# A change to a kernel

A Trainium2 kernel in raw Bass. Each change is traced through the code before it is run; then its result is given, and at the end why.

## The inputs

From the reference program:

~~~python
kernel_name = 'mk_gnn_resnorm_d1_gnn_r32_f2cac2'
_drawn_inputs = setup_inputs
def setup_inputs(seed: int=0):
    np.random.seed(seed)
    _w = jnp.asarray
    def _rec_inputs():
        import jax
        import jax.numpy as jnp
        _gk = jax.random.key(seed)
        x = -0.000202 + 1 * jax.random.normal(jax.random.fold_in(_gk, 1), (50000, 256), jnp.float32)
        src = jax.random.randint(jax.random.fold_in(_gk, 2), (50000,), 0, 50000, jnp.int32)
        dst = jnp.minimum((50000 * jax.random.uniform(jax.random.fold_in(_gk, 3), (50000,)) ** 2.0).astype(jnp.int32), 49999)
        _o = jnp.argsort(dst, stable=True)
        src = src[_o]
        dst = dst[_o]
        edge_attr_64 = -5.3897e-05 + 0.999841 * jax.random.normal(jax.random.fold_in(_gk, 12), (50000, 64), jnp.float32)
        edge_weight1 = jax.random.uniform(jax.random.fold_in(_gk, 13), (50000, 1), jnp.float32, 0.0, 0.999998)
        return (x, src, dst, edge_attr_64, edge_weight1)
    x, src, dst, edge_attr_64, edge_weight1 = _rec_inputs()
    def _L0_gnn_setup():
        import jax, jax.numpy as jnp
        import numpy as np
        LOG2 = float(np.log(2.0))
        def ssp(x):
            return jax.nn.softplus(x) - LOG2
        N_ATOMS, N_EDGES, N_HF, N_RBF = (25000, 12500, 256, 64)
        key = jax.random.key(seed)
        ks = jax.random.split(key, 16)
        s = 1.0 / np.sqrt(N_HF)
        sr = 1.0 / np.sqrt(N_RBF)
        return {'x': jax.random.normal(ks[0], (N_ATOMS, N_HF), jnp.float32), 'rbf': jax.random.normal(ks[1], (N_EDGES, N_RBF), jnp.float32), 'dist_cut': jax.random.uniform(ks[2], (N_EDGES, 1), jnp.float32), 'idx_i': jax.random.randint(ks[3], (N_EDGES,), 0, N_ATOMS), 'idx_j': jax.random.randint(ks[4], (N_EDGES,), 0, N_ATOMS), 'W_in2f': jax.random.normal(ks[5], (N_HF, N_HF), jnp.float32) * s, 'Wf1': jax.random.normal(ks[6], (N_RBF, N_HF), jnp.float32) * sr, 'bf1': jnp.zeros((N_HF,), jnp.float32), 'Wf2': jax.random.normal(ks[7], (N_HF, N_HF), jnp.float32) * s, 'bf2': jnp.zeros((N_HF,), jnp.float32), 'Wo1': jax.random.normal(ks[8], (N_HF, N_HF), jnp.float32) * s, 'bo1': jnp.zeros((N_HF,), jnp.float32), 'Wo2': jax.random.normal(ks[9], (N_HF, N_HF), jnp.float32) * s, 'bo2': jnp.zeros((N_HF,), jnp.float32)}
    _L0_gnn_all = _L0_gnn_setup()
    _L0_gnn_in = {k: v for k, v in _L0_gnn_all.items() if k in ('W_in2f', 'Wf1', 'bf1', 'Wf2', 'bf2', 'Wo1', 'bo1', 'Wo2', 'bo2')}
    del _L0_gnn_all
    return {'x': x, 'src': src, 'dst': dst, 'edge_attr_64': edge_attr_64, 'edge_weight1': edge_weight1, 'L0_gnn_W_in2f': _L0_gnn_in['W_in2f'], 'L0_gnn_Wf1': _L0_gnn_in['Wf1'], 'L0_gnn_bf1': _L0_gnn_in['bf1'], 'L0_gnn_Wf2': _L0_gnn_in['Wf2'], 'L0_gnn_bf2': _L0_gnn_in['bf2'], 'L0_gnn_Wo1': _L0_gnn_in['Wo1'], 'L0_gnn_bo1': _L0_gnn_in['bo1'], 'L0_gnn_Wo2': _L0_gnn_in['Wo2'], 'L0_gnn_bo2': _L0_gnn_in['bo2']}
def setup_inputs(seed=0):
    import zlib
    import numpy as np
    out = dict(_drawn_inputs(seed))
    spreads = {'L0_gnn_bf1': (0.0, 0.8),
     'L0_gnn_bf2': (0.0, 0.509),
     'L0_gnn_bo1': (0.0, 0.336),
     'L0_gnn_bo2': (0.0, 0.1)}
    factors = {}
    for name, (base, spread) in spreads.items():
        noise = np.random.default_rng([zlib.crc32(name.encode()), seed]).standard_normal(out[name].shape)
        drawn = base * np.exp(spread * noise) if base else spread * noise
        out[name] = jnp.asarray(drawn.astype(out[name].dtype))
    for name, factor in factors.items():
        out[name] = (out[name] * factor).astype(out[name].dtype)
    return out
~~~

## The kernel

This version passes the check below. Parts that the changes do not touch are left out, as marked.

~~~python
from contextlib import ExitStack
import concourse.bass as bass
from concourse import mybir
ALU = mybir.AluOpType
ACT = mybir.ActivationFunctionType
F32 = mybir.dt.float32
F32R = mybir.dt.float32r
I32 = mybir.dt.int32
P = 128
R = 4
RING = 8
EARLY = 22
LOG2 = 0.6931471805599453
EXP_CAP = 40.0
EPS = 1e-5
class Group:
    def __init__(self, number, parity, nth, rows):
        self.n, self.par, self.nth, self.rows = number, parity, nth, rows
        self.p = rows // R
        early = isinstance(number, int) and number < EARLY
        self.slot = number % RING if early else parity
        self.last = number - (RING if early else 2)
def wait(eng, sem, value):
    if isinstance(value, int) and value <= 0:
        return
    eng.wait_ge(sem, value)
def build(nc, t, out):
    N, D = t["x"].shape
    E = t["src"].shape[0]
    A = t["edge_attr_64"].shape[1]
    H = D // P
    ROWS = R * P
    assert D == 2 * P and 2 * A == P and E == N and E % R == 0
    G = -(-E // ROWS)
    TAIL = E - (G - 1) * ROWS
    def group(n):
        return Group(n, n % 2, n // 2 + 1, ROWS if n < G - 1 else TAIL)
    def run(eng, *stages, peel=0, start=0):
        lags = [lag for _, lag in stages]
        first = max(max(lags) + 2, peel, start)
        first += (G - 1 - first) % 2
        rounds = (G - 1 - first) // 2
        def straight(steps):
            for s in steps:
                for stage, lag in stages:
                    if 0 <= s - lag < G:
                        stage(group(s - lag))
        straight(range(start, first))
        with eng.Fori(0, rounds) as i:
            for u in range(2):
                for stage, lag in stages:
                    k = first + u - lag
                    stage(Group(i * 2 + k, k % 2, i + (k // 2 + 1), ROWS))
        straight(range(first + 2 * rounds, G + max(lags)))
    acc = nc.dram_tensor("acc", [N + 2 * P, D], F32, kind="Internal").ap()
    with ExitStack() as ctx:
        def sb(name, shape, dt=F32):
            return ctx.enter_context(nc.sbuf_tensor(name, shape, dt))
        def sem(name):
            return ctx.enter_context(nc.semaphore(name))
        bank = [ctx.enter_context(nc.psum_tensor(f"bank{i}", [P, 512], F32)) for i in range(8)]
        ident = sb("ident", [P, P])
        before = sb("before", [P, 3, P])
        ones = sb("ones", [2, P])
        ones_r = sb("ones_r", [2, P], F32R)
        w_in, wf2, wo1, wo2 = (sb(n, [P, H, D]) for n in ("w_in", "wf2", "wo1", "wo2"))
        w_in_h, w_in_l, wf2_h, wf2_l, wo1_h, wo1_l = (
            sb(n, [P, H, D], F32R) for n in ("w_in_h", "w_in_l", "wf2_h", "wf2_l", "wo1_h", "wo1_l"))
        wf1 = sb("wf1", [P, D])
        wf1_h = sb("wf1_h", [P, D], F32R)
        wf1_hl = sb("wf1_hl", [P, D], F32R)
        bf1, bf2, bo1 = (sb(n, [P, H]) for n in ("bf1", "bf2", "bo1"))
        neg_bf1 = sb("neg_bf1", [P, H])
        bo1_less = sb("bo1_less", [P, H])
        bf1_two = sb("bf1_two", [P, H, 2])
        bias_w = sb("bias_w", [P, H])
        bo2 = sb("bo2", [2, D])
        bo2_h, bo2_l = sb("bo2_h", [2, D], F32R), sb("bo2_l", [2, D], F32R)
# ... lines 79 to 85 left out
        half = sb("half", [P, 1])
        neg_half = sb("neg_half", [P, R])
        CLEAR = 2
# ... lines 89 to 96 left out
        absz, expz, lnz, ssp = (sb(n, [P, H, 512]) for n in ("absz", "expz", "lnz", "ssp"))
        ssp_h, ssp_l = (sb(n, [P, 2, H, R, P], F32R) for n in ("ssp_h", "ssp_l"))
        same = sb("same", [P, 2, 2, 3, P], F32R)
        junk = sb("junk", [P, 2, 3, P])
        earlier = sb("earlier", [P, 2, R])
        move = sb("move", [P, R])
        h_sb, msg = (sb(n, [P, H, 512]) for n in ("h_sb", "msg"))
        msg_h, msg_l = (sb(n, [P, H, R, P], F32R) for n in ("msg_h", "msg_l"))
        m_h, m_l = (sb(n, [P, R, D], F32R) for n in ("m_h", "m_l"))
        y = sb("y", [P, 2, R, D])
        m_in, x_in, res = (sb(n, [P, 2, R, D]) for n in ("m_in", "x_in", "res"))
        capped = absz
        sums = [b[:, u] for b in (y, m_in, x_in, res) for u in range(2)]
        assert len(sums) == RING
        normed = y
        ssp2 = sb("ssp2", [P, 2, H, R, P])
        squares = msg
        total, neg_mean, square, veps, rstd = (sb(n, [P, 2, R]) for n in ("total", "neg_mean", "square", "veps", "rstd"))
        dve_own = sem("dve_own")
        const_in = sem("const_in")
        rows_in = sem("rows_in")
        rows_zero = sem("rows_zero")
        zeros_made = sem("zeros_made")
        rows_cast = sem("rows_cast")
# ... lines 121 to 130 left out
        added = sem("added")
# ... lines 132 to 144 left out
        msg_sb = sem("msg_sb")
        msgh_sb, msgl_sb = sem("msgh_sb"), sem("msgl_sb")
        m_ps = sem("m_ps")
        mh_sb, ml_sb = sem("mh_sb"), sem("ml_sb")
        y_ps, y_sb = sem("y_ps"), sem("y_sb")
        pool_step, sp_step = sem("pool_step"), sem("sp_step")
        m_got = [sem(f"m_got{u}") for u in range(2)]
        x_got = [sem(f"x_got{u}") for u in range(2)]
        mt_ps = sem("mt_ps")
        cap2, exp2, ln2, ssp2_sb = (sem(n) for n in ("cap2", "exp2", "ln2", "ssp2_sb"))
        o_ps = sem("o_ps")
        res_sb, mean_sb = sem("res_sb"), sem("mean_sb")
        square_sb = sem("square_sb")
        veps_sb = sem("veps_sb")
        rstd_sb, norm_sb = sem("rstd_sb"), sem("norm_sb")
        stored = [sem(f"stored{u}") for u in range(2)]
        SCATTERS_FROM = 9
        CAUGHT_UP = EARLY + 7
        assert (CAUGHT_UP - SCATTERS_FROM) * 5 // 2 >= (CAUGHT_UP - 6) * 2 + 1
        block = ctx.enter_context(nc.Block())
        CONSTS = 13
        CLEARS = N // P // CLEAR
        CLEARS_A_STEP = 20
        assert N // P % CLEAR == 0
        def rows_of(ap, g):
            return ap[bass.ds(g.n * ROWS, g.rows)]
        def col(table, r, g):
            return table[0:g.p, r, bass.ds(g.n, 1)]
        @block.sync
        def _(sp):
# ... lines 175 to 179 left out
            for k in range(2):
                sp.dma_start(wf1[k * A:(k + 1) * A, :], t["L0_gnn_Wf1"]).then_inc(const_in, 16)
            for w, name in ((w_in, "L0_gnn_W_in2f"), (wf2, "L0_gnn_Wf2"), (wo1, "L0_gnn_Wo1"), (wo2, "L0_gnn_Wo2")):
                sp.dma_start(w[:], t[name].rearrange("(h p) n -> p h n", p=P)).then_inc(const_in, 16)
            for b, name in ((bf1, "L0_gnn_bf1"), (bf2, "L0_gnn_bf2"), (bo1, "L0_gnn_bo1")):
                for h in range(H):
                    sp.dma_start(b[:, h:h + 1], t[name][h * P:(h + 1) * P].rearrange("(p a) -> p a", a=1)).then_inc(const_in, 16)
            sp.dma_start(bo2[:], t["L0_gnn_bo2"].partition_broadcast(2)).then_inc(const_in, 16)
            def load_dst(g):
                wait(sp, xt_ps, (g.n - 1) * 2)
                sp.sem_inc(sp_step, 1)
                sp.dma_start(dst_ix[g.par][0:g.p], rows_of(t["dst"], g).rearrange("(p r) -> p r", r=R)).then_inc(dst_in[g.par], 16)
            def load_attr(g):
                wait(sp, at_ps, g.n - 1)
                sp.sem_inc(sp_step, 1)
                for k in range(2):
                    sp.dma_start(attr[0:g.p, g.par, :, k, :], rows_of(t["edge_attr_64"], g).rearrange("(p r) a -> p r a", r=R)).then_inc(attr_in[g.par], 16)
            def load_src(g):
                wait(sp, same_ready, (g.n - 1) * R)
                sp.sem_inc(sp_step, 1)
                sp.dma_start(srcb[:, g.par, 0:g.rows], rows_of(t["src"], g).partition_broadcast(P)).then_inc(srcb_in[g.par], 16)
            def clear(g):
                if isinstance(g.n, int) and g.n * CLEARS_A_STEP <= CLEARS:
                    for c in range(g.n * CLEARS_A_STEP, min((g.n + 1) * CLEARS_A_STEP, CLEARS)):
                        sp.dma_start(acc[c * CLEAR * P:(c + 1) * CLEAR * P, :].rearrange("(p k) d -> p (k d)", k=CLEAR), zeros[:, 0:CLEAR * D]).then_inc(cleared, 16)
                    if (g.n + 1) * CLEARS_A_STEP > CLEARS:
                        rest = N + 2 * P - CLEARS * CLEAR * P
                        sp.dma_start(acc[CLEARS * CLEAR * P:N + 2 * P, :].rearrange("(p k) d -> p (k d)", k=4), zeros[0:rest // 4, 0:4 * D]).then_inc(cleared, 16)
            sp.wait_ge(zeros_made, 1)
            run(sp, (load_dst, 0), (load_attr, 0), (load_src, 2), (clear, 0), peel=CLEARS // CLEARS_A_STEP + 1)
            sp.wait_ge(added, 16 * R * G)
            def fetch_m(g):
                wait(sp, mt_ps, (g.n - 1) * H)
                sp.sem_inc(sp_step, 1)
                sp.dma_start(m_in[0:g.p, g.par].rearrange("p r d -> p (r d)"), rows_of(acc, g).rearrange("(p r) d -> p (r d)", r=R)).then_inc(m_got[g.par], 16)
            def fetch_x(g):
                wait(sp, res_sb, g.n - 1)
                sp.sem_inc(sp_step, 1)
                sp.dma_start(x_in[0:g.p, g.par].rearrange("p r d -> p (r d)"), rows_of(t["x"], g).rearrange("(p r) d -> p (r d)", r=R)).then_inc(x_got[g.par], 16)
            def store(g):
                wait(sp, norm_sb, g.n + 1)
                sp.sem_inc(sp_step, 1)
                sp.dma_start(rows_of(out, g).rearrange("(p r) d -> p (r d)", r=R), normed[0:g.p, g.par].rearrange("p r d -> p (r d)")).then_inc(stored[g.par], 16)
            run(sp, (fetch_m, 0), (fetch_x, 1), (store, 5))
            for u in range(2):
                sp.wait_ge(stored[u], 16 * len(range(u, G, 2)))
        @block.gpsimd
        def _(pool):
            pool.memset(ident[:], 0.0).then_inc(pool_step, 1)
            pool.memset(before[:], 1.0).then_inc(pool_step, 1)
            pool.memset(neg_half[:], -0.5).then_inc(made, 1)
            pool.memset(half[:], 0.5).then_inc(made, 1)
            pool.memset(ones[:], 1.0).then_inc(made, 1)
            pool.iota(spare_i[:], [[0, 1]], base=N, channel_multiplier=1).then_inc(made, 1)
            pool.wait_ge(pool_step, 2)
            pool.affine_select(out=ident[:], in_=ident[:], compare_op=ALU.not_equal, fill=1.0, base=0,
                               pattern=[[-1, P]], channel_multiplier=1).then_inc(made, 1)
            for k in (0, 2):
                pool.affine_select(out=before[:, k], in_=before[:, k], compare_op=ALU.is_gt, fill=0.0, base=0,
                                   pattern=[[-1, P]], channel_multiplier=1).then_inc(made, 1)
            pool.memset(zeros[:], 0.0).then_inc(zeros_made, 1)
            def gather(r):
                def stage(g):
                    pool.wait_ge(dst_in[g.par], g.nth * 16)
                    wait(pool, xt_ps, (g.n - 1) * 2)
                    pool.sem_inc(pool_step, 1)
                    pool.indirect_dma_start(xg[g.par][r][0:g.p, :], None, t["x"],
                                            bass.IndirectOffsetOnAxis(ap=dst_ix[g.par][0:g.p, r:r + 1], axis=0)).then_inc(xg_in[g.par][r], 16)
                return stage
            def scatter(r):
                def stage(g):
                    if isinstance(g.n, int) and g.n == 0 and r == 0:
                        pool.wait_ge(cleared, 16 * (CLEARS + 1))
                    wait(pool, src_ready, g.n + 1)
                    wait(pool, y_sb, g.n * 2 + r // 2 + 1)
                    if r % 2 == 0:
                        wait(pool, added, (g.n * R + r) * 16)
                    pool.sem_inc(pool_step, 1)
                    pool.indirect_dma_start(acc, bass.IndirectOffsetOnAxis(ap=src_ix[g.slot][r][0:g.p, :], axis=0),
                                            sums[g.slot][0:g.p, r], None, compute_op=ALU.add).then_inc(added, 16)
                return stage
            pairs = 0
            for s in range(CAUGHT_UP):
                pairs_now = max(0, min((s - 5) * 2 + 1, (s + 1 - SCATTERS_FROM) * 5 // 2))
                todo = pairs_now - pairs
                for r in range(R):
                    for pair in range(pairs + r * todo // R, pairs + (r + 1) * todo // R):
                        for k in range(2):
                            scatter(pair % 2 * 2 + k)(group(pair // 2))
                    gather(r)(group(s))
                pairs = pairs_now
            run(pool, (scatter(2), 6), (scatter(3), 6), (gather(0), 0), (gather(1), 0), (scatter(0), 5), (scatter(1), 5),
                (gather(2), 0), (gather(3), 0), start=CAUGHT_UP)
            def norm(g):
                pool.wait_ge(veps_sb, g.n + 1)
                pool.tensor_tensor(rstd[0:g.p, g.par], veps[0:g.p, g.par], neg_half[0:g.p], ALU.pow).then_inc(rstd_sb, 1)
                pool.wait_ge(rstd_sb, g.n + 1)
                if not isinstance(g.n, int) or g.n >= 2:
                    pool.wait_ge(stored[g.par], (g.nth - 1) * 16)
                pool.sem_inc(pool_step, 1)
                for r in range(R):
                    last = pool.tensor_scalar(normed[0:g.p, g.par, r], res[0:g.p, g.par, r], neg_mean[0:g.p, g.par, r:r + 1],
                                              rstd[0:g.p, g.par, r:r + 1], ALU.add, ALU.mult)
                last.then_inc(norm_sb, 1)
            run(pool, (norm, 0))
        @block.tensor
        def _(pe):
            pe.wait_ge(made, 7)
            pe.wait_ge(rows_cast, 1)
            for k in range(2):
                if k == 1:
# ... lines 291 to 305 left out
            def turn_x(q):
                def stage(g):
                    for k in range(2):
                        pe.wait_ge(xg_in[g.par][2 * q + k], g.nth * 16)
                    wait(pe, xl_sb, (g.n - 1) * 2 + q + 1)
                    for h in range(H):
                        for k in range(2):
                            c = (h * 2 + k) * P
                            last = pe.transpose(bank[q][:, c:c + g.p], xg[g.par][2 * q + k][0:g.p, h * P:(h + 1) * P], ident[0:g.p, 0:g.p])
                    last.then_inc(xt_ps, 1)
                return stage
# ... lines 317 to 334 left out
            def h_of(m):
                def stage(g):
                    if m == 0:
                        pe.wait_ge(xl_sb, g.n * 2 + 2)
                    wait(pe, h_kept, g.n * H + m)
                    transposed(m, bank[4][:].rearrange("f (r e) -> f r e", r=R)[:, :, 0:g.p], w_in_h, w_in_l,
                               [x_h[:, g.par, k, :, 0:g.p] for k in range(H)], [x_l[:, g.par, k, :, 0:g.p] for k in range(H)]).then_inc(h_ps, 1)
                return stage
            def w_of(m):
                def stage(g):
                    if m == 0:
                        pe.wait_ge(sspl_sb, g.n * H + H)
                    wait(pe, msg_sb, g.n * H + m)
                    transposed(m, bank[5][:].rearrange("f (r e) -> f r e", r=R)[:, :, 0:g.p], wf2_h, wf2_l,
                               [ssp_h[:, g.par, k, :, 0:g.p] for k in range(H)], [ssp_l[:, g.par, k, :, 0:g.p] for k in range(H)]).then_inc(w_ps, 1)
                return stage
            def out1(q):
                def stage(g):
                    if q == 0:
                        pe.wait_ge(msgl_sb, g.n * H + H)
                    wait(pe, ml_sb, g.n * R + 2 * q)
                    for k in range(2):
                        last = three(bank[6][0:g.p, k * D:(k + 1) * D],
                                     [msg_h[:, h, 2 * q + k, 0:g.p] for h in range(H)], [msg_l[:, h, 2 * q + k, 0:g.p] for h in range(H)],
                                     [wo1_h[:, h] for h in range(H)], [wo1_l[:, h] for h in range(H)])
                    last.then_inc(m_ps, 1)
                return stage
            def summed(q):
                def stage(g):
                    pe.wait_ge(ml_sb, g.n * R + 2 * q + 2)
                    if q == 0:
                        pe.wait_ge(same_ready, g.n * R + R)
                    wait(pe, y_sb, g.n * 2 + q)
                    for k in range(2):
                        o = bank[7][0:g.p, k * D:(k + 1) * D]
                        terms = [(b, m, r) for b, r in (((0, 2 * q), (1, 2 * q + 1)) if k == 0 else ((2, 2 * q + 1),)) for m in (m_h, m_l)]
                        for n, (b, m, r) in enumerate(terms):
                            last = pe.matmul(o, same[0:g.p, g.par, q, b, 0:g.p], m[0:g.p, r], start=n == 0, stop=n == len(terms) - 1)
                    last.then_inc(y_ps, 1)
                return stage
            pe.wait_ge(const_made, 1)
            run(pe, (w_of(1), 2), (turn_a, 0), (summed(0), 3), (h_of(0), 1), (summed(1), 3), (filter1, 0), (turn_x(0), 0),
                (out1(0), 2), (turn_x(1), 0), (w_of(0), 1), (h_of(1), 1), (out1(1), 2))
            def turn2(g):
                pe.wait_ge(m_got[g.par], g.nth * 16)
                wait(pe, ssp2_sb, (g.n - 1) * H)
                for h in range(H):
                    for r in range(R):
                        last = pe.transpose(bank[2 * g.par + h][:, r * P:r * P + g.p], m_in[0:g.p, g.par, r, h * P:(h + 1) * P], ident[0:g.p, 0:g.p])
                    last.then_inc(mt_ps, 1)
            def out2(g):
                pe.wait_ge(ssp2_sb, g.n * H + H)
                wait(pe, res_sb, g.n - 1)
                for q in range(2):
                    for k in range(2):
                        o = bank[4 + 2 * g.par + q][0:g.p, k * D:(k + 1) * D]
                        for h in range(H):
                            pe.matmul(o, ssp2[:, g.par, h, 2 * q + k, 0:g.p], wo2[:, h, :], start=h == 0, stop=False)
                        last = pe.matmul(o, ones_r[:, 0:g.p], bo2_hl[:], start=False, stop=True)
                    last.then_inc(o_ps, 1)
            run(pe, (turn2, 0), (out2, 1))
        @block.scalar
        def _(act):
            act.preload_act_table_set("natural_log_exp_and_others")
            def high(out_, in_, done):
                act.activation(out_, in_, ACT.Copy).then_inc(done, 1)
            def x_high(q):
                def stage(g):
                    act.wait_ge(xt_ps, g.n * 2 + q + 1)
                    wait(act, h_ps, (g.n - 1) * H)
                    high(x_h[:, g.par, :, 2 * q:2 * q + 2, 0:g.p], bank[q][:].rearrange("f (h k e) -> f h k e", h=H, k=2)[:, :, :, 0:g.p], xh_sb)
                return stage
# ... lines 407 to 410 left out
            def absolute(h):
                def stage(g):
                    act.wait_ge(z_ps, g.n + 1)
                    act.activation(absz[:, h], bank[2 + h][:], ACT.Abs, bias=bf1[:, h:h + 1]).then_inc(abs_sb, 1)
                return stage
            def expo(h):
                def stage(g):
                    act.wait_ge(abs_sb, g.n * H + h + 1)
                    act.activation(expz[:, h], absz[:, h], ACT.Exp, scale=-1.0).then_inc(exp_sb, 1)
                return stage
            def loga(h):
                def stage(g):
                    act.wait_ge(exp_sb, g.n * H + h + 1)
                    wait(act, ssp_sb, (g.n - 1) * H + h + 1)
                    act.activation(lnz[:, h], expz[:, h], ACT.Ln, bias=half[:], scale=0.5).then_inc(ln_sb, 1)
                return stage
            def ssp_high(h):
                def stage(g):
                    act.wait_ge(ssp_sb, g.n * H + h + 1)
                    wait(act, w_ps, (g.n - 1) * H)
                    high(ssp_h[:, g.par, h], ssp[:, h].rearrange("m (r e) -> m r e", r=R), ssph_sb)
                return stage
            def keep_h(m):
                def stage(g):
                    act.wait_ge(h_ps, g.n * H + m + 1)
                    wait(act, msg_sb, (g.n - 1) * H + m + 1)
                    act.activation(h_sb[:, m], bank[4][:], ACT.Copy).then_inc(h_kept, 1)
                return stage
            def msg_high(m):
                def stage(g):
                    act.wait_ge(msg_sb, g.n * H + m + 1)
                    wait(act, m_ps, g.n * 2)
                    high(msg_h[:, m], msg[:, m].rearrange("f (r e) -> f r e", r=R), msgh_sb)
                return stage
            def m_high(q):
                def stage(g):
                    act.wait_ge(m_ps, g.n * 2 + q + 1)
                    wait(act, y_ps, (g.n - 1) * 2 + q + 1)
                    for k in range(2):
                        r = 2 * q + k
                        act.activation(m_h[0:g.p, r], bank[6][0:g.p, k * D:(k + 1) * D], ACT.Copy, scale=col(wgt_t, r, g)).then_inc(mh_sb, 1)
                return stage
            def keep_y(q):
                def stage(g):
                    act.wait_ge(y_ps, g.n * 2 + q + 1)
                    wait(act, added, (g.last * R + 2 * q + 2) * 16)
                    act.activation(sums[g.slot][0:g.p, 2 * q:2 * q + 2].rearrange("e k d -> e (k d)"), bank[7][0:g.p], ACT.Copy).then_inc(y_sb, 1)
                return stage
            act.wait_ge(const_made, 1)
            run(act, (keep_y(0), 4), (msg_high(1), 3), (ssp_high(0), 2), (ssp_high(1), 2), (keep_h(0), 2), (absolute(0), 1),
                (absolute(1), 1), (expo(0), 1), (m_high(0), 3), (keep_y(1), 4), (expo(1), 1), (x_high(0), 1), (loga(0), 1),
                (loga(1), 1), (x_high(1), 1), (keep_h(1), 2), (m_high(1), 3), (a_high, 0), (msg_high(0), 2), peel=EARLY + 4)
            def softplus2(g):
                for h in range(H):
                    act.wait_ge(cap2, g.n * H + h + 1)
                    act.activation(expz[:, h], capped[:, h], ACT.Exp).then_inc(exp2, 1)
                for h in range(H):
                    act.wait_ge(exp2, g.n * H + h + 1)
                    wait(act, ssp2_sb, (g.n - 1) * H + h + 1)
                    act.activation(lnz[:, h], expz[:, h], ACT.Ln, bias=half[:], scale=0.5).then_inc(ln2, 1)
            def deviation(g):
                act.wait_ge(mean_sb, g.n + 1)
                wait(act, veps_sb, g.n - 1)
                for r in range(R):
                    last = act.activation(squares[0:g.p, r // 2, r % 2 * D:(r % 2 + 1) * D], res[0:g.p, g.par, r], ACT.Square,
                                          bias=neg_mean[0:g.p, g.par, r:r + 1], accum_out=square[0:g.p, g.par, r:r + 1])
                last.then_inc(square_sb, 1)
            run(act, (softplus2, 0), (deviation, 2))
        @block.vector
        def _(dve):
            dve.memset(rows_i[:], 0).then_inc(dve_own, 1)
            dve.memset(rows_f[:, 1], 0.0).then_inc(dve_own, 1)
            dve.wait_ge(dve_own, 2)
            dve.sem_inc(rows_zero, 1)
            dve.wait_ge(rows_in, 16 * 4)
            dve.tensor_copy(rows_f[:, 0], rows_i[:]).then_inc(rows_cast, 1)
            dve.wait_ge(made, 7)
            dve.tensor_copy(spare_f[:, 0:1], spare_i[:]).then_inc(dve_own, 1)
            dve.tensor_scalar(spare_f[:, 1:2], spare_i[:], float(P), None, ALU.add).then_inc(dve_own, 1)
            for k, table in enumerate((src_t, wgt_t)):
                dve.wait_ge(tab_ps, k + 1)
                dve.tensor_copy(table[:].rearrange("p r g -> p (r g)"), bank[k][:, 0:R * G]).then_inc(dve_own, 1)
            dve.wait_ge(dve_own, 6)
            for k in range(2):
                dve.tensor_scalar(to_spare[:, k::2], src_t[:, k::2], -1.0, spare_f[:, k:k + 1], ALU.mult, ALU.add).then_inc(tab_sb, 1)
            def low(out_, whole, high, done, count=1):
                dve.tensor_tensor(out_, whole, high.bitcast(F32), ALU.subtract).then_inc(done, count)
            dve.wait_ge(const_in, 16 * CONSTS)
            for k in range(2):
                dve.tensor_copy(bf1_two[:, :, k], bf1[:]).then_inc(dve_own, 1)
            dve.wait_ge(dve_own, 8)
            dve.sem_inc(two_made, 1)
            for w, wh in ((w_in, w_in_h), (wf2, wf2_h), (wo1, wo1_h), (wf1, wf1_h), (bo2, bo2_h)):
                dve.tensor_copy(wh[:], w[:]).then_inc(dve_own, 1)
            dve.tensor_copy(wf1_hl[0:A], wf1[0:A]).then_inc(dve_own, 1)
            dve.tensor_copy(ones_r[:], ones[:]).then_inc(dve_own, 1)
            dve.tensor_scalar(neg_bf1[:], bf1[:], -1.0, None, ALU.mult).then_inc(dve_own, 1)
            dve.tensor_scalar(bo1_less[:], bo1[:], LOG2, None, ALU.subtract).then_inc(dve_own, 1)
            dve.wait_ge(dve_own, 17)
            for w, wh, wl in ((w_in, w_in_h, w_in_l), (wf2, wf2_h, wf2_l), (wo1, wo1_h, wo1_l), (bo2, bo2_h, bo2_l)):
                low(wl[:], w[:], wh[:], dve_own)
            low(wf1_hl[A:P], wf1[A:P], wf1_h[A:P], dve_own)
            dve.wait_ge(bias_ps, 1)
            dve.tensor_tensor(bias_w[:], bf2[:], bank[3][:, 0:2 * H:2], ALU.add).then_inc(dve_own, 1)
            dve.wait_ge(dve_own, 23)
            dve.tensor_scalar(bo2[:], bo2_l[:].bitcast(F32), ident[0:2, 1:2], None, ALU.mult).then_inc(dve_own, 1)
            dve.wait_ge(dve_own, 24)
            dve.scalar_tensor_tensor(out=bo2_hl[:], in0=bo2_h[:].bitcast(F32), scalar=ident[0:2, 0:1], in1=bo2[:],
                                     op0=ALU.mult, op1=ALU.add).then_inc(const_made, 1)
            def x_low(q):
                def stage(g):
                    dve.wait_ge(xh_sb, g.n * 2 + q + 1)
                    wait(dve, h_ps, (g.n - 1) * H)
                    low(x_l[:, g.par, :, 2 * q:2 * q + 2, 0:g.p], bank[q][:].rearrange("f (h k e) -> f h k e", h=H, k=2)[:, :, :, 0:g.p],
                        x_h[:, g.par, :, 2 * q:2 * q + 2, 0:g.p], xl_sb)
                return stage
# ... lines 527 to 530 left out
            def compare(g):
                dve.wait_ge(srcb_in[g.par], g.nth * 16)
                wait(dve, y_ps, (g.n - 1) * 2)
                sources = srcb[0:g.p, g.par, 0:R * g.p].rearrange("x (e r) -> x r e", r=R)
# ... lines 535 to 540 left out
                for q in range(2):
                    for k, b in blocks:
                        dve.tensor_tensor_reduce(out=junk[0:g.p, q, b, 0:g.p], in0=same[0:g.p, g.par, q, b, 0:g.p].bitcast(F32),
                                                 in1=before[0:g.p, b, 0:g.p], scale=1.0, scalar=0.0, op0=ALU.mult, op1=ALU.add,
                                                 accum_out=earlier[0:g.p, g.par, 2 * q + k:2 * q + k + 1]).then_inc(earlier_ready, 1)
            def target(g):
                dve.wait_ge(earlier_ready, g.n * R + R)
# ... lines 548 to 554 left out
            def message(m):
                def stage(g):
                    dve.wait_ge(h_kept, g.n * H + m + 1)
                    dve.wait_ge(w_ps, g.n * H + m + 1)
                    wait(dve, msgl_sb, (g.n - 1) * H + m + 1)
                    dve.scalar_tensor_tensor(out=msg[:, m], in0=bank[5][:], scalar=bias_w[:, m:m + 1], in1=h_sb[:, m],
                                             op0=ALU.add, op1=ALU.mult).then_inc(msg_sb, 1)
                return stage
            def msg_low(m):
                def stage(g):
                    dve.wait_ge(msgh_sb, g.n * H + m + 1)
                    wait(dve, m_ps, g.n * 2)
                    low(msg_l[:, m], msg[:, m].rearrange("f (r e) -> f r e", r=R), msg_h[:, m], msgl_sb)
                return stage
            def m_low(q):
                def stage(g):
                    wait(dve, y_ps, (g.n - 1) * 2 + q + 1)
                    dve.wait_ge(mh_sb, g.n * R + 2 * q + 2)
                    for k in range(2):
                        r = 2 * q + k
                        dve.scalar_tensor_tensor(out=m_l[0:g.p, r], in0=bank[6][0:g.p, k * D:(k + 1) * D], scalar=col(wgt_t, r, g),
                                                 in1=m_h[0:g.p, r].bitcast(F32), op0=ALU.mult, op1=ALU.subtract).then_inc(ml_sb, 1)
                return stage
            def softplus(h):
                def stage(g):
                    dve.wait_ge(ln_sb, g.n * H + h + 1)
                    wait(dve, sspl_sb, (g.n - 1) * H + h + 1)
                    dve.scalar_tensor_tensor(out=ssp[:, h], in0=bank[2 + h][:], scalar=neg_bf1[:, h:h + 1], in1=lnz[:, h],
                                             op0=ALU.max, op1=ALU.add).then_inc(ssp_sb, 1)
                return stage
            def ssp_low(h):
                def stage(g):
                    dve.wait_ge(ssph_sb, g.n * H + h + 1)
                    wait(dve, w_ps, (g.n - 1) * H)
                    low(ssp_l[:, g.par, h], ssp[:, h].rearrange("m (r e) -> m r e", r=R), ssp_h[:, g.par, h], sspl_sb)
                return stage
            run(dve, (m_low(0), 3), (message(0), 2), (x_low(0), 1), (softplus(0), 1), (softplus(1), 1), (x_low(1), 1),
                (m_low(1), 3), (message(1), 2), (a_low, 0), (msg_low(0), 2), (target, 3), (msg_low(1), 2), (ssp_low(0), 1),
                (ssp_low(1), 1), (compare, 2), peel=EARLY + 3)
            def cap_2(g):
                for h in range(H):
                    dve.wait_ge(mt_ps, g.n * H + h + 1)
                    wait(dve, exp2, (g.n - 1) * H + h + 1)
                    dve.tensor_scalar(capped[:, h], bank[2 * g.par + h][:], bo1[:, h:h + 1], EXP_CAP, ALU.add, ALU.min).then_inc(cap2, 1)
            def softplus_2(g):
                wait(dve, o_ps, (g.n - 1) * 2)
                for h in range(H):
                    dve.wait_ge(ln2, g.n * H + h + 1)
                    dve.scalar_tensor_tensor(out=ssp2[:, g.par, h].rearrange("m r n -> m (r n)"), in0=bank[2 * g.par + h][:],
                                             scalar=bo1_less[:, h:h + 1], in1=lnz[:, h], op0=ALU.add, op1=ALU.max).then_inc(ssp2_sb, 1)
            def residual(g):
                dve.wait_ge(x_got[g.par], g.nth * 16)
                wait(dve, norm_sb, g.n - 1)
                for r in range(R):
                    if r % 2 == 0:
                        dve.wait_ge(o_ps, g.n * 2 + r // 2 + 1)
                    last = dve.scalar_tensor_tensor(out=res[0:g.p, g.par, r], in0=x_in[0:g.p, g.par, r], scalar=2.0,
                                                    in1=bank[4 + 2 * g.par + r // 2][0:g.p, (r % 2) * D:(r % 2 + 1) * D],
                                                    op0=ALU.mult, op1=ALU.add, accum_out=total[0:g.p, g.par, r:r + 1])
                last.then_inc(res_sb, 1)
                dve.wait_ge(res_sb, g.n + 1)
                dve.tensor_scalar(neg_mean[0:g.p, g.par], total[0:g.p, g.par], -1.0 / D, None, ALU.mult).then_inc(mean_sb, 1)
            def variance(g):
                dve.wait_ge(square_sb, g.n + 1)
                dve.tensor_scalar(veps[0:g.p, g.par], square[0:g.p, g.par], 1.0 / D, EPS, ALU.mult, ALU.add).then_inc(veps_sb, 1)
            run(dve, (cap_2, 0), (variance, 3), (residual, 2), (softplus_2, 0))
_OUT = (50000, 256)
def kernel(**inputs):
    import numpy as np
    import concourse.bacc as bacc
    from concourse.bass_utils import run_bass_kernel_spmd
    nc = bacc.Bacc("TRN2", target_bir_lowering=False, num_devices=1)
    arrays, t = {}, {}
    for name, value in inputs.items():
        a = np.ascontiguousarray(value)
        arrays[f"in_{name}"] = a
        t[name] = nc.dram_tensor(f"in_{name}", a.shape, mybir.dt.from_np(a.dtype), kind="ExternalInput").ap()
    out = nc.dram_tensor("out_0", _OUT, F32, kind="ExternalOutput").ap()
# ... lines 633 to 635 left out
~~~

## The check

Each version is built for the chip and then run in the instruction-level simulator with its race detector on. The run must end, and the outputs must be finite and agree with the reference within bounds. A version can fail by a data race, a semaphore race, a deadlock, NaN or inf, wrong values, a read of memory that it has not written, or a refusal by the build. The simulator fills memory that was never written with NaN and refuses most reads of bytes that still belong to an earlier tile. The race detector takes semaphore waits and drains, with what follows from them, as order. Queue order serves between TensorE's matmuls and transposes, except in the row-tile case below; on another engine it does not order a compute instruction's write after an earlier compute instruction's read, whatever the distance. It also counts as data races, when nothing orders them, two engines on one PSUM bank and 32-partition quadrant, reads included; two matmuls from different row tiles of one tiling mode into one bank and quadrant; and two Pool instructions in which different Q7 cores both read or both write the same 16 partitions, the cores being counted from each operand's start partition. A wait on an engine's compute instruction covers its earlier compute instructions. Most reads of SBUF or PSUM bytes last written under another tensor's name are refused, padding included.

## Change 1, to the kernel above

~~~diff
--- before.py
+++ after.py
@@ -11,7 +11,7 @@
 RING = 8
 EARLY = 22
 LOG2 = 0.6931471805599453
-EXP_CAP = 40.0
+EXP_MAX = 2.0 ** 57
 EPS = 1e-5
 class Group:
     def __init__(self, number, parity, nth, rows):
@@ -52,6 +52,11 @@
                     k = first + u - lag
                     stage(Group(i * 2 + k, k % 2, i + (k // 2 + 1), ROWS))
         straight(range(first + 2 * rounds, G + max(lags)))
+    def second(*stages):
+        for s in range(G + max(lag for _, lag in stages)):
+            for stage, lag in stages:
+                if 0 <= s - lag < G:
+                    stage(group(s - lag))
     acc = nc.dram_tensor("acc", [N + 2 * P, D], F32, kind="Internal").ap()
     with ExitStack() as ctx:
         def sb(name, shape, dt=F32):
@@ -64,8 +69,8 @@
         ones = sb("ones", [2, P])
         ones_r = sb("ones_r", [2, P], F32R)
         w_in, wf2, wo1, wo2 = (sb(n, [P, H, D]) for n in ("w_in", "wf2", "wo1", "wo2"))
-        w_in_h, w_in_l, wf2_h, wf2_l, wo1_h, wo1_l = (
-            sb(n, [P, H, D], F32R) for n in ("w_in_h", "w_in_l", "wf2_h", "wf2_l", "wo1_h", "wo1_l"))
+        w_in_h, w_in_l, wf2_h, wf2_l, wo1_h, wo1_l, wo2_h, wo2_l = (
+            sb(n, [P, H, D], F32R) for n in ("w_in_h", "w_in_l", "wf2_h", "wf2_l", "wo1_h", "wo1_l", "wo2_h", "wo2_l"))
         wf1 = sb("wf1", [P, D])
         wf1_h = sb("wf1_h", [P, D], F32R)
         wf1_hl = sb("wf1_hl", [P, D], F32R)
@@ -104,14 +109,15 @@
         msg_h, msg_l = (sb(n, [P, H, R, P], F32R) for n in ("msg_h", "msg_l"))
         m_h, m_l = (sb(n, [P, R, D], F32R) for n in ("m_h", "m_l"))
         y = sb("y", [P, 2, R, D])
-        m_in, x_in, res = (sb(n, [P, 2, R, D]) for n in ("m_in", "x_in", "res"))
-        capped = absz
+        DEPTH = 3
+        m_in, x_in, res = (sb(n, [P, DEPTH, R, D]) for n in ("m_in", "x_in", "res"))
+        grown = [absz, expz]
         sums = [b[:, u] for b in (y, m_in, x_in, res) for u in range(2)]
         assert len(sums) == RING
         normed = y
-        ssp2 = sb("ssp2", [P, 2, H, R, P])
+        ssp2, ssp2_h, ssp2_l = ssp, ssp_h, ssp_l
         squares = msg
-        total, neg_mean, square, veps, rstd = (sb(n, [P, 2, R]) for n in ("total", "neg_mean", "square", "veps", "rstd"))
+        total, neg_mean, square, veps, rstd = (sb(n, [P, DEPTH, R]) for n in ("total", "neg_mean", "square", "veps", "rstd"))
         dve_own = sem("dve_own")
         const_in = sem("const_in")
         rows_in = sem("rows_in")
@@ -148,10 +154,10 @@
         mh_sb, ml_sb = sem("mh_sb"), sem("ml_sb")
         y_ps, y_sb = sem("y_ps"), sem("y_sb")
         pool_step, sp_step = sem("pool_step"), sem("sp_step")
-        m_got = [sem(f"m_got{u}") for u in range(2)]
-        x_got = [sem(f"x_got{u}") for u in range(2)]
+        m_got = [sem(f"m_got{u}") for u in range(DEPTH)]
+        x_got = [sem(f"x_got{u}") for u in range(DEPTH)]
         mt_ps = sem("mt_ps")
-        cap2, exp2, ln2, ssp2_sb = (sem(n) for n in ("cap2", "exp2", "ln2", "ssp2_sb"))
+        cap2, exp2, ln2, ssp2_sb, ssp2h_sb, ssp2l_sb = (sem(n) for n in ("cap2", "exp2", "ln2", "ssp2_sb", "ssp2h_sb", "ssp2l_sb"))
         o_ps = sem("o_ps")
         res_sb, mean_sb = sem("res_sb"), sem("mean_sb")
         square_sb = sem("square_sb")
@@ -207,20 +213,21 @@
                         sp.dma_start(acc[CLEARS * CLEAR * P:N + 2 * P, :].rearrange("(p k) d -> p (k d)", k=4), zeros[0:rest // 4, 0:4 * D]).then_inc(cleared, 16)
             sp.wait_ge(zeros_made, 1)
             run(sp, (load_dst, 0), (load_attr, 0), (load_src, 2), (clear, 0), peel=CLEARS // CLEARS_A_STEP + 1)
-            sp.wait_ge(added, 16 * R * G)
             def fetch_m(g):
-                wait(sp, mt_ps, (g.n - 1) * H)
-                sp.sem_inc(sp_step, 1)
-                sp.dma_start(m_in[0:g.p, g.par].rearrange("p r d -> p (r d)"), rows_of(acc, g).rearrange("(p r) d -> p (r d)", r=R)).then_inc(m_got[g.par], 16)
+                if g.n == 0:
+                    sp.wait_ge(added, 16 * R * G)
+                wait(sp, mt_ps, (g.n - DEPTH + 1) * H)
+                u = g.n % DEPTH
+                sp.dma_start(m_in[0:g.p, u].rearrange("p r d -> p (r d)"), rows_of(acc, g).rearrange("(p r) d -> p (r d)", r=R)).then_inc(m_got[u], 16)
             def fetch_x(g):
-                wait(sp, res_sb, g.n - 1)
-                sp.sem_inc(sp_step, 1)
-                sp.dma_start(x_in[0:g.p, g.par].rearrange("p r d -> p (r d)"), rows_of(t["x"], g).rearrange("(p r) d -> p (r d)", r=R)).then_inc(x_got[g.par], 16)
+                wait(sp, res_sb, g.n - DEPTH + 1)
+                u = g.n % DEPTH
+                sp.dma_start(x_in[0:g.p, u].rearrange("p r d -> p (r d)"), rows_of(t["x"], g).rearrange("(p r) d -> p (r d)", r=R)).then_inc(x_got[u], 16)
             def store(g):
-                wait(sp, norm_sb, g.n + 1)
-                sp.sem_inc(sp_step, 1)
+                sp.wait_ge(norm_sb, g.n + 1)
                 sp.dma_start(rows_of(out, g).rearrange("(p r) d -> p (r d)", r=R), normed[0:g.p, g.par].rearrange("p r d -> p (r d)")).then_inc(stored[g.par], 16)
-            run(sp, (fetch_m, 0), (fetch_x, 1), (store, 5))
+            sp.wait_ge(added, 16 * R * EARLY)
+            second((fetch_x, 0), (fetch_m, 2), (store, 7))
             for u in range(2):
                 sp.wait_ge(stored[u], 16 * len(range(u, G, 2)))
         @block.gpsimd
@@ -271,17 +278,16 @@
             run(pool, (scatter(2), 6), (scatter(3), 6), (gather(0), 0), (gather(1), 0), (scatter(0), 5), (scatter(1), 5),
                 (gather(2), 0), (gather(3), 0), start=CAUGHT_UP)
             def norm(g):
+                u = g.n % DEPTH
                 pool.wait_ge(veps_sb, g.n + 1)
-                pool.tensor_tensor(rstd[0:g.p, g.par], veps[0:g.p, g.par], neg_half[0:g.p], ALU.pow).then_inc(rstd_sb, 1)
+                pool.tensor_tensor(rstd[0:g.p, u], veps[0:g.p, u], neg_half[0:g.p], ALU.pow).then_inc(rstd_sb, 1)
                 pool.wait_ge(rstd_sb, g.n + 1)
-                if not isinstance(g.n, int) or g.n >= 2:
-                    pool.wait_ge(stored[g.par], (g.nth - 1) * 16)
-                pool.sem_inc(pool_step, 1)
+                wait(pool, stored[g.par], (g.nth - 1) * 16)
                 for r in range(R):
-                    last = pool.tensor_scalar(normed[0:g.p, g.par, r], res[0:g.p, g.par, r], neg_mean[0:g.p, g.par, r:r + 1],
-                                              rstd[0:g.p, g.par, r:r + 1], ALU.add, ALU.mult)
+                    last = pool.tensor_scalar(normed[0:g.p, g.par, r], res[0:g.p, u, r], neg_mean[0:g.p, u, r:r + 1],
+                                              rstd[0:g.p, u, r:r + 1], ALU.add, ALU.mult)
                 last.then_inc(norm_sb, 1)
-            run(pool, (norm, 0))
+            second((norm, 0))
         @block.tensor
         def _(pe):
             pe.wait_ge(made, 7)
@@ -376,23 +382,26 @@
             run(pe, (w_of(1), 2), (turn_a, 0), (summed(0), 3), (h_of(0), 1), (summed(1), 3), (filter1, 0), (turn_x(0), 0),
                 (out1(0), 2), (turn_x(1), 0), (w_of(0), 1), (h_of(1), 1), (out1(1), 2))
             def turn2(g):
-                pe.wait_ge(m_got[g.par], g.nth * 16)
+                u = g.n % DEPTH
+                pe.wait_ge(m_got[u], (g.n // DEPTH + 1) * 16)
                 wait(pe, ssp2_sb, (g.n - 1) * H)
                 for h in range(H):
                     for r in range(R):
-                        last = pe.transpose(bank[2 * g.par + h][:, r * P:r * P + g.p], m_in[0:g.p, g.par, r, h * P:(h + 1) * P], ident[0:g.p, 0:g.p])
+                        last = pe.transpose(bank[2 * g.par + h][:, r * P:r * P + g.p], m_in[0:g.p, u, r, h * P:(h + 1) * P], ident[0:g.p, 0:g.p])
                     last.then_inc(mt_ps, 1)
             def out2(g):
-                pe.wait_ge(ssp2_sb, g.n * H + H)
+                pe.wait_ge(ssp2l_sb, g.n + 1)
                 wait(pe, res_sb, g.n - 1)
                 for q in range(2):
                     for k in range(2):
+                        r = 2 * q + k
                         o = bank[4 + 2 * g.par + q][0:g.p, k * D:(k + 1) * D]
                         for h in range(H):
-                            pe.matmul(o, ssp2[:, g.par, h, 2 * q + k, 0:g.p], wo2[:, h, :], start=h == 0, stop=False)
+                            for stat, mov in ((ssp2_h, wo2_h), (ssp2_h, wo2_l), (ssp2_l, wo2_h)):
+                                pe.matmul(o, stat[:, g.par, h, r, 0:g.p], mov[:, h], start=h == 0 and stat is ssp2_h and mov is wo2_h, stop=False)
                         last = pe.matmul(o, ones_r[:, 0:g.p], bo2_hl[:], start=False, stop=True)
                     last.then_inc(o_ps, 1)
-            run(pe, (turn2, 0), (out2, 1))
+            second((out2, 2), (turn2, 0))
         @block.scalar
         def _(act):
             act.preload_act_table_set("natural_log_exp_and_others")
@@ -460,22 +469,28 @@
             run(act, (keep_y(0), 4), (msg_high(1), 3), (ssp_high(0), 2), (ssp_high(1), 2), (keep_h(0), 2), (absolute(0), 1),
                 (absolute(1), 1), (expo(0), 1), (m_high(0), 3), (keep_y(1), 4), (expo(1), 1), (x_high(0), 1), (loga(0), 1),
                 (loga(1), 1), (x_high(1), 1), (keep_h(1), 2), (m_high(1), 3), (a_high, 0), (msg_high(0), 2), peel=EARLY + 4)
-            def softplus2(g):
+            def expo2(g):
                 for h in range(H):
-                    act.wait_ge(cap2, g.n * H + h + 1)
-                    act.activation(expz[:, h], capped[:, h], ACT.Exp).then_inc(exp2, 1)
-                for h in range(H):
-                    act.wait_ge(exp2, g.n * H + h + 1)
-                    wait(act, ssp2_sb, (g.n - 1) * H + h + 1)
-                    act.activation(lnz[:, h], expz[:, h], ACT.Ln, bias=half[:], scale=0.5).then_inc(ln2, 1)
+                    act.wait_ge(mt_ps, g.n * H + h + 1)
+                    wait(act, ln2, g.n - 1)
+                    act.activation(grown[g.par][:, h], bank[2 * g.par + h][:], ACT.Exp, bias=bo1[:, h:h + 1]).then_inc(exp2, 1)
+            def loga2(g):
+                act.wait_ge(cap2, g.n + 1)
+                wait(act, ssp2_sb, g.n * H)
+                act.activation(lnz[:], grown[g.par][:], ACT.Ln, scale=0.5).then_inc(ln2, 1)
+            def ssp2_high(g):
+                act.wait_ge(ssp2_sb, (g.n + 1) * H)
+                wait(act, o_ps, (g.n - 1) * 2)
+                act.activation(ssp2_h[:, g.par].rearrange("m h r e -> m (h r e)"), ssp2[:].rearrange("m h n -> m (h n)"), ACT.Copy).then_inc(ssp2h_sb, 1)
             def deviation(g):
+                u = g.n % DEPTH
                 act.wait_ge(mean_sb, g.n + 1)
-                wait(act, veps_sb, g.n - 1)
+                wait(act, veps_sb, g.n - DEPTH + 1)
                 for r in range(R):
-                    last = act.activation(squares[0:g.p, r // 2, r % 2 * D:(r % 2 + 1) * D], res[0:g.p, g.par, r], ACT.Square,
-                                          bias=neg_mean[0:g.p, g.par, r:r + 1], accum_out=square[0:g.p, g.par, r:r + 1])
+                    last = act.activation(squares[0:g.p, r // 2, r % 2 * D:(r % 2 + 1) * D], res[0:g.p, u, r], ACT.Square,
+                                          bias=neg_mean[0:g.p, u, r:r + 1], accum_out=square[0:g.p, u, r:r + 1])
                 last.then_inc(square_sb, 1)
-            run(act, (softplus2, 0), (deviation, 2))
+            second((expo2, 0), (ssp2_high, 1), (loga2, 0), (deviation, 3))
         @block.vector
         def _(dve):
             dve.memset(rows_i[:], 0).then_inc(dve_own, 1)
@@ -500,21 +515,21 @@
                 dve.tensor_copy(bf1_two[:, :, k], bf1[:]).then_inc(dve_own, 1)
             dve.wait_ge(dve_own, 8)
             dve.sem_inc(two_made, 1)
-            for w, wh in ((w_in, w_in_h), (wf2, wf2_h), (wo1, wo1_h), (wf1, wf1_h), (bo2, bo2_h)):
+            for w, wh in ((w_in, w_in_h), (wf2, wf2_h), (wo1, wo1_h), (wo2, wo2_h), (wf1, wf1_h), (bo2, bo2_h)):
                 dve.tensor_copy(wh[:], w[:]).then_inc(dve_own, 1)
             dve.tensor_copy(wf1_hl[0:A], wf1[0:A]).then_inc(dve_own, 1)
             dve.tensor_copy(ones_r[:], ones[:]).then_inc(dve_own, 1)
             dve.tensor_scalar(neg_bf1[:], bf1[:], -1.0, None, ALU.mult).then_inc(dve_own, 1)
             dve.tensor_scalar(bo1_less[:], bo1[:], LOG2, None, ALU.subtract).then_inc(dve_own, 1)
-            dve.wait_ge(dve_own, 17)
-            for w, wh, wl in ((w_in, w_in_h, w_in_l), (wf2, wf2_h, wf2_l), (wo1, wo1_h, wo1_l), (bo2, bo2_h, bo2_l)):
+            dve.wait_ge(dve_own, 18)
+            for w, wh, wl in ((w_in, w_in_h, w_in_l), (wf2, wf2_h, wf2_l), (wo1, wo1_h, wo1_l), (wo2, wo2_h, wo2_l), (bo2, bo2_h, bo2_l)):
                 low(wl[:], w[:], wh[:], dve_own)
             low(wf1_hl[A:P], wf1[A:P], wf1_h[A:P], dve_own)
             dve.wait_ge(bias_ps, 1)
             dve.tensor_tensor(bias_w[:], bf2[:], bank[3][:, 0:2 * H:2], ALU.add).then_inc(dve_own, 1)
-            dve.wait_ge(dve_own, 23)
+            dve.wait_ge(dve_own, 25)
             dve.tensor_scalar(bo2[:], bo2_l[:].bitcast(F32), ident[0:2, 1:2], None, ALU.mult).then_inc(dve_own, 1)
-            dve.wait_ge(dve_own, 24)
+            dve.wait_ge(dve_own, 26)
             dve.scalar_tensor_tensor(out=bo2_hl[:], in0=bo2_h[:].bitcast(F32), scalar=ident[0:2, 0:1], in1=bo2[:],
                                      op0=ALU.mult, op1=ALU.add).then_inc(const_made, 1)
             def x_low(q):
@@ -592,32 +607,38 @@
                 (m_low(1), 3), (message(1), 2), (a_low, 0), (msg_low(0), 2), (target, 3), (msg_low(1), 2), (ssp_low(0), 1),
                 (ssp_low(1), 1), (compare, 2), peel=EARLY + 3)
             def cap_2(g):
+                dve.wait_ge(exp2, (g.n + 1) * H)
+                z = grown[g.par][:].rearrange("m h n -> m (h n)")
+                dve.tensor_scalar(z, z, EXP_MAX, 1.0, ALU.min, ALU.add).then_inc(cap2, 1)
+            def softplus_2(g):
+                dve.wait_ge(ln2, g.n + 1)
+                wait(dve, ssp2l_sb, g.n)
                 for h in range(H):
-                    dve.wait_ge(mt_ps, g.n * H + h + 1)
-                    wait(dve, exp2, (g.n - 1) * H + h + 1)
-                    dve.tensor_scalar(capped[:, h], bank[2 * g.par + h][:], bo1[:, h:h + 1], EXP_CAP, ALU.add, ALU.min).then_inc(cap2, 1)
-            def softplus_2(g):
+                    dve.scalar_tensor_tensor(out=ssp2[:, h], in0=bank[2 * g.par + h][:], scalar=bo1_less[:, h:h + 1],
+                                             in1=lnz[:, h], op0=ALU.add, op1=ALU.max).then_inc(ssp2_sb, 1)
+            def ssp2_low(g):
+                dve.wait_ge(ssp2h_sb, g.n + 1)
                 wait(dve, o_ps, (g.n - 1) * 2)
-                for h in range(H):
-                    dve.wait_ge(ln2, g.n * H + h + 1)
-                    dve.scalar_tensor_tensor(out=ssp2[:, g.par, h].rearrange("m r n -> m (r n)"), in0=bank[2 * g.par + h][:],
-                                             scalar=bo1_less[:, h:h + 1], in1=lnz[:, h], op0=ALU.add, op1=ALU.max).then_inc(ssp2_sb, 1)
+                low(ssp2_l[:, g.par].rearrange("m h r e -> m (h r e)"), ssp2[:].rearrange("m h n -> m (h n)"),
+                    ssp2_h[:, g.par].rearrange("m h r e -> m (h r e)"), ssp2l_sb)
             def residual(g):
-                dve.wait_ge(x_got[g.par], g.nth * 16)
-                wait(dve, norm_sb, g.n - 1)
+                u = g.n % DEPTH
+                dve.wait_ge(x_got[u], (g.n // DEPTH + 1) * 16)
+                wait(dve, norm_sb, g.n - DEPTH + 1)
                 for r in range(R):
                     if r % 2 == 0:
                         dve.wait_ge(o_ps, g.n * 2 + r // 2 + 1)
-                    last = dve.scalar_tensor_tensor(out=res[0:g.p, g.par, r], in0=x_in[0:g.p, g.par, r], scalar=2.0,
+                    last = dve.scalar_tensor_tensor(out=res[0:g.p, u, r], in0=x_in[0:g.p, u, r], scalar=2.0,
                                                     in1=bank[4 + 2 * g.par + r // 2][0:g.p, (r % 2) * D:(r % 2 + 1) * D],
-                                                    op0=ALU.mult, op1=ALU.add, accum_out=total[0:g.p, g.par, r:r + 1])
+                                                    op0=ALU.mult, op1=ALU.add, accum_out=total[0:g.p, u, r:r + 1])
                 last.then_inc(res_sb, 1)
                 dve.wait_ge(res_sb, g.n + 1)
-                dve.tensor_scalar(neg_mean[0:g.p, g.par], total[0:g.p, g.par], -1.0 / D, None, ALU.mult).then_inc(mean_sb, 1)
+                dve.tensor_scalar(neg_mean[0:g.p, u], total[0:g.p, u], -1.0 / D, None, ALU.mult).then_inc(mean_sb, 1)
             def variance(g):
+                u = g.n % DEPTH
                 dve.wait_ge(square_sb, g.n + 1)
-                dve.tensor_scalar(veps[0:g.p, g.par], square[0:g.p, g.par], 1.0 / D, EPS, ALU.mult, ALU.add).then_inc(veps_sb, 1)
-            run(dve, (cap_2, 0), (variance, 3), (residual, 2), (softplus_2, 0))
+                dve.tensor_scalar(veps[0:g.p, u], square[0:g.p, u], 1.0 / D, EPS, ALU.mult, ALU.add).then_inc(veps_sb, 1)
+            second((variance, 4), (softplus_2, 1), (cap_2, 0), (residual, 2), (ssp2_low, 1))
 _OUT = (50000, 256)
 def kernel(**inputs):
     import numpy as np
~~~

### Trace

1. The diff, in order.
   - `EXP_CAP` becomes `EXP_MAX = 2.0 ** 57`.
   - New helper `second(*stages)`: a fully unrolled pipeline with integer group numbers.
   - New tensors `wo2_h` and `wo2_l`.
   - `m_in`, `x_in`, `res` and the five small statistics tensors go from 2 to `DEPTH = 3` slots.
   - `grown = [absz, expz]` replaces `capped`. `ssp2`, `ssp2_h` and `ssp2_l` alias `ssp`, `ssp_h` and `ssp_l`.
   - `m_got` and `x_got` become three semaphores each; `ssp2h_sb` and `ssp2l_sb` are new.
   - SP: `added` is waited at 16·R·EARLY before the second pass and in full inside `fetch_m(0)`; stages are `(fetch_x, 0), (fetch_m, 2), (store, 7)`.
   - Pool: `norm` indexes by `u`.
   - PE: `turn2` and `out2` change, with stages `(out2, 2), (turn2, 0)`.
   - ACT: `expo2`, `ssp2_high`, `loga2`, `deviation`.
   - DVE: constant preparation with new counts, then `variance`, `softplus_2`, `cap_2`, `residual`, `ssp2_low`.

2. Constants: do the `dve_own` counts agree? The value is 8 before the casts. Six casts in the loop, then `wf1_hl[0:A]`, `ones_r`, `neg_bf1` and `bo1_less` make ten, so 18, matching `wait_ge(dve_own, 18)`. Five `low` calls, `wf1_hl[A:P]` and `bias_w` make seven, so 25, and `bo2` makes 26. Both waits match. `wo2` arrives under `const_in`, which is waited in full before the casts. This closes.

3. Space: removing the old `ssp2` frees 2·2·4·128·4 = 8 KiB per partition. `wo2_h` and `wo2_l` add 4 KiB, and three third slots add 12 KiB. Net growth is about 8 KiB. The total cannot be formed because several allocations are left out, so no finding rests on it.

4. Is the early `fetch_x` safe against the ring of sums? `x_in[:, 0]` and `x_in[:, 1]` serve slots 4 and 5, used only by groups below 22. `wait_ge(added, 16 * R * EARLY)` asks for 1408. A scatter pair with even `r` waits `added >= (g.n * R + r) * 16`, so the first pair of group 22 is issued only after 1408. No later scatter can help fill that count, and the early scatters' reads are over. `x_in[:, 2]` is no sum slot. The early fetch is ordered.

5. SP's second pass by hand, G = 98.
   - Trip 0: `fetch_x(0)`, whose wait value is 0 - 3 + 1 = -2 and is skipped.
   - Trip 1: `fetch_x(1)`, value -1, skipped.
   - Trip 2: `fetch_x(2)`, value 0, skipped. Then `fetch_m(0)`: waits for all scatters, skips its `mt_ps` wait, and loads `m_in[:, 0]` with `m_got[0]` going to 16.
   - Trip 3: `fetch_x(3)` first, with `wait(sp, res_sb, g.n - DEPTH + 1)`, value 1, a real wait. Only after it comes `fetch_m(1)`, which is 3 - 2.
   So `m_in[:, 1]` is requested only after `res_sb` reaches 1.

6. Who raises `res_sb`? Only `residual`, through `last.then_inc(res_sb, 1)`. For group 0 it waits `o_ps >= 1`, then 2, before it can finish. `o_ps` is raised only by `out2`. Can `out2(0)` run before `fetch_m(1)`?

7. PE's second pass by hand, stages `(out2, 2), (turn2, 0)`.
   - Trip 0: `out2` is out of range; `turn2(0)` waits `m_got[0] >= 16`, then raises `mt_ps` to 2.
   - Trip 1: `out2` is still out of range; `turn2(1)` waits `m_got[1] >= (1 // 3 + 1) * 16 = 16`.
   - Trip 2: `out2(0)`, then `turn2(2)`.
   `out2(0)` therefore stands behind the wait of `turn2(1)` in PE's own instruction stream. The Trainium skill's architecture page gives each engine one stream with its own program counter, and TensorE's reorder window pulls only LDWEIGHTS ahead; matmuls stay in program order. `out2(0)` cannot pass that blocked wait.

8. The loop of dependencies then reads: `turn2(1)` needs `m_got[1]`; this needs `fetch_m(1)`; SP reaches it only past `fetch_x(3)`; this needs `res_sb >= 1`; this needs `residual(0)`; this needs `o_ps` from `out2(0)`; this comes after `turn2(1)`. Might something outside break it? `m_got[1]` has no other increment, `res_sb` is not used in the first pass, and both waits have positive values. `Fori` does not appear, so all numbers are plain integers. The cycle is closed.

9. Does ACT offer a second obstacle? Its trip 0 is `expo2(0)` and `loga2(0)`. Trip 1 begins with `expo2(1)`, which waits `mt_ps >= 3`, raised only by `turn2(1)`. `ssp2_high(0)` comes after it, so `ssp2l_sb`, needed by `out2(0)`, also depends on `turn2(1)`. This is a second route into the same missing `fetch_m(1)`, and even moving `out2(0)` forward on PE would not free it.

10. Is anything met before the stall?
   - `expo2(0)` overwrites `absz`, last read in the first pass. `m_got[0]` follows the full `added` wait, whose chain runs back through the sums, messages and softplus of all groups.
   - `expo2(0)` reads banks 0 and 1 after the matching `mt_ps` increments; `softplus_2(0)` reads them after `ln2`, which follows `cap2` and `exp2`, so ACT and DVE do not meet in a bank.
   - `cap_2(0)` runs in place elementwise after both `exp2` increments, and `loga2(0)` waits `cap2`.
   - `softplus_2(0)` writes `ssp` after the first pass's readers.
   - The `min` bounds a large finite exponential before the logarithm, and half of 2^57 + 1 is an ordinary input to `Ln`.
   No earlier fault shows in the printed lines.

11. Later places, briefly: `out2` has three products per `h`, with `start` true only on the first. `store`, `norm` and `deviation` use matching slots. None of these is reached for group 0.

12. Weighing: the cycle of steps 5 to 8 does not depend on timing. After the first pass, SP should stop at `fetch_x(3)`, PE at `turn2(1)`, ACT at `expo2(1)`, with DVE and Pool behind them. The forecast is a deadlock early in the second pass.

Verdict before the run: it deadlocks (chance of passing: 2 in 100).

### Result

The version deadlocked.

~~~text
DeadlockException: Deadlock detected!
simulate(): machine quiescent with 56 timeline(s) still parked — deadlock:
  core 0 I-10042: parked on SemWait { wait: SyncWait { sync_type: semaphore, id: 164, ant_name: Some("mt_ps"), wait_mode: sem_ge_imm, wait_value: Some(3), wait_reg: None }, receive_overhead_ns: 8 }
  core 0 I-13713: parked on SemWait { wait: SyncWait { sync_type: semaphore, id: 166, ant_name: Some("exp2"), wait_mode: sem_ge_imm, wait_value: Some(4), wait_reg: None }, receive_overhead_ns: 7 }
  core 0 I-2711: parked on SemWait { wait: SyncWait { sync_type: semaphore, id: 175, ant_name: Some("veps_sb"), wait_mode: sem_ge_imm, wait_value: Some(1), wait_reg: None }, receive_overhead_ns: 35 }
[cut]
~~~

## Trying a fix

Steps 5 to 9 found it. In the cut message, `mt_ps` 3 is `expo2(1)`, `exp2` 4 is `cap_2(1)`, and `veps_sb` 1 is `norm(0)`. Repair: `fetch_m` precedes `fetch_x`; `residual` also precedes `cap_2`, or `cap_2(2)` recloses the loop through `fetch_m(2)`.

~~~diff
--- before.py
+++ after.py
@@ -228,5 +228,5 @@
                 sp.dma_start(rows_of(out, g).rearrange("(p r) d -> p (r d)", r=R), normed[0:g.p, g.par].rearrange("p r d -> p (r d)")).then_inc(stored[g.par], 16)
             sp.wait_ge(added, 16 * R * EARLY)
-            second((fetch_x, 0), (fetch_m, 2), (store, 7))
+            second((fetch_m, 2), (fetch_x, 0), (store, 7))
             for u in range(2):
                 sp.wait_ge(stored[u], 16 * len(range(u, G, 2)))
@@ -639,5 +639,5 @@
                 dve.wait_ge(square_sb, g.n + 1)
                 dve.tensor_scalar(veps[0:g.p, u], square[0:g.p, u], 1.0 / D, EPS, ALU.mult, ALU.add).then_inc(veps_sb, 1)
-            second((variance, 4), (softplus_2, 1), (cap_2, 0), (residual, 2), (ssp2_low, 1))
+            second((variance, 4), (softplus_2, 1), (residual, 2), (cap_2, 0), (ssp2_low, 1))
 _OUT = (50000, 256)
 def kernel(**inputs):
~~~

`fetch_m(k)` now follows only `fetch_x(k+1)`, hence `residual(k-2)`, which needs `out2(k-2)` and no longer stands behind `cap_2(k)`. `out2(k-2)` precedes `turn2(k)` on PE, so the waits descend to earlier groups. Three early `fetch_x` loads remain. No count or allocation changes, and slot reuse is still guarded by the same waits. A value or race fault in the second pass could still have been hidden; those chains close in the printed lines. Chance of passing: 86 in 100.

The patched version failed with a data race.

~~~text
RaceCondition: Single-core race (core 0)
WRITE(msg) without proper synchronization with prior op WRITE(msg) which is Activation instruction #2831, but this WRITE is only synchronized with Activation instructions through #2829.
Prior Instruction I-11773 : ACT Activation wait:S[veps_sb]>=93 out=[dt.float32@msg_set:[[1024, 128], [1, 256]], dt.float32@square_set+8:[[12, 128], [1, 1]]] in=[dt.float32@res_set+2048:[[3072, 128], [1, 256]], dt.float32@neg_mean_set+8:[[12, 128], [1, 1]], 1, 0] func=ActivationFunctionType.Square 
Current Instruction I-11779 : ACT Activation wait:S[veps_sb]>=94 out=[dt.float32@msg_set:[[1024, 128], [1, 256]], dt.float32@square_set:[[12, 128], [1, 1]]] in=[dt.float32@res_set:[[3072, 128], [1, 256]], dt.float32@neg_mean_set:[[12, 128], [1, 1]], 1, 0] func=ActivationFunctionType.Square 
~~~

### A second try, on top of the first

The deadlock is gone; a race it hid now shows. On ACT, `veps_sb` 93 is `deviation(95)` and 94 is `deviation(96)`: each waits for `g.n - 2`, as `DEPTH` is 3. Both write the single buffer `squares`, alias of `msg`. Normally `loga2` or `ssp2_high`, run just before, waits on a DVE step behind `variance(g.n - 1)`. In trip 99 neither remains: `mean_sb` for group 96 comes from `residual` in DVE trip 98, behind only `variance(94)`. The change set this off by loosening the wait from `g.n - 1` to `g.n - DEPTH + 1` and moving `variance` to lag 4. The repair must order the previous group's squares: waiting for `g.n` covers `variance(g.n - 1)`, hence `square_sb` of that group, and still guards the three-slot `square`.

~~~diff
--- before.py
+++ after.py
@@ -486,5 +486,5 @@
                 u = g.n % DEPTH
                 act.wait_ge(mean_sb, g.n + 1)
-                wait(act, veps_sb, g.n - DEPTH + 1)
+                wait(act, veps_sb, g.n)
                 for r in range(R):
                     last = act.activation(squares[0:g.p, r // 2, r % 2 * D:(r % 2 + 1) * D], res[0:g.p, u, r], ACT.Square,
~~~

`deviation(96)` and `deviation(97)` now wait for `veps_sb` 96 and 97, which follow the previous group's last square, so every rewrite of `squares` is ordered. No cycle forms: `variance(g.n - 1)` needs only the previous `deviation` and earlier DVE trips, none of which needs the waiting one. The other single buffers, `lnz` and `ssp2`, keep explicit previous-group waits through the drain. What remains is a last-group race or the value check, which no run has reached. Chance of passing: 88 in 100.

The patched version passed the check.

The run confirms that both faults are cured (the patched version was not run on a chip); it tested neither first-try hunk alone. Forecast one's "Three early `fetch_x` loads remain" is false: `fetch_m(0)` precedes `fetch_x(2)`, so two remain; issuing that load earlier would mend this. Its "follows only `fetch_x(k+1)`" omits `store(k-6)`, which stands ahead on the same queue from `k = 6` on; the `norm` that it waits for needs only earlier loads, so no cycle comes of it. Its "those chains close" is false for `squares`. Cause two wrongly blames "loosening the wait": `veps_sb` 95 would count only through `variance(94)`.

## Why change 1 failed

A load must not stand behind a wait for a result that needs that load. The issue order in the `second(...)` calls decides this. Before the change, `fetch_m` had lag 0 and `fetch_x` lag 1, so the needed load came first.

For the race, the check's rule decides: queue order on ACT does not order these rewrites, so a wait must. Before the change, `(variance, 3), (residual, 2)` put `variance(g.n - 1)` ahead of `residual(g.n)` on DVE, so `mean_sb` ordered the squares. Lag 4 for `variance` removed that order, and in the drain neither `loga2` nor `ssp2_high` supplied it for groups 96 and 97. Nothing in the second pass reads `squares`, only the sums in `square`, so this race could change no output; the added wait gives the order that the check asks for.

A chip should hang on the first fault too (not run): the code fixes the cycle, and the Trainium skill's DMA page puts semaphore waits on the issuing sequencer.

The trace in hindsight. The real cause of the deadlock was reached, and steps 5 to 8 decided it. Step 11's "matching slots" passes over `squares = msg`, a single buffer; the deadlock hid its race, which shows only in the drain, because `loga2` and `ssp2_high` order the earlier groups.

The counts 18, 25 and 26 for `dve_own`, 1408 for `added` and the 98 groups recount correctly. Step 9's second route is confirmed by the first message. A third route was not listed: on DVE `ssp2_low(0)` stands behind `cap_2(1)`. Both routes remain in the patched version, harmless once `fetch_m(1)` is issued freely.

The trace also stopped before the next cycle: with only the two fetches swapped, `residual(0)` would still stand behind `cap_2(2)`, which needs `fetch_m(2)`, itself behind `fetch_x(3)`. Step 3 formed no space total; since the simulator ran, space was not refused.

To carry over. When a change reorders or deepens DMA prefetches on one queue, list the queue's waits in issue order and check that no fetch stands behind a wait on a result that needs that same fetch, counting also what the consuming engines queue ahead of producing that result. When lags change, check each single buffer again, the drain included, where stages that supply its order in earlier trips have ended.
